# A change to a kernel

A Trainium2 kernel in raw Bass. Each change is traced through the code before it is run; then its result is given, and at the end why.

## The inputs

The reference program's inputs, by name, type and shape:

~~~text
L0_attn_x: float32 [16, 512, 256]
L0_attn_ln0_w: float32 [256]
L0_attn_ln0_b: float32 [256]
L0_attn_ln1_w: float32 [4, 256]
L0_attn_ln1_b: float32 [4, 256]
L0_attn_ln2_w: float32 [4, 256]
L0_attn_ln2_b: float32 [4, 256]
L0_attn_time_decay: float32 [4, 256]
L0_attn_time_first: float32 [4, 256]
L0_attn_tmk: float32 [4, 256]
L0_attn_tmv: float32 [4, 256]
L0_attn_tmr: float32 [4, 256]
L0_attn_Wk: float32 [4, 256, 256]
L0_attn_Wv: float32 [4, 256, 256]
L0_attn_Wr: float32 [4, 256, 256]
L0_attn_Wo: float32 [4, 256, 256]
L0_attn_cmk: float32 [4, 256]
L0_attn_cmr: float32 [4, 256]
L0_attn_Wck: float32 [4, 1024, 256]
L0_attn_Wcv: float32 [4, 256, 1024]
L0_attn_Wcr: float32 [4, 256, 256]
L0_ffn_Wc: float32 [256, 32, 4]
L0_ffn_bc: float32 [32, 4]
L0_ffn_W1: float32 [32, 4, 256, 32]
L0_ffn_b1: float32 [32, 4, 32]
L0_ffn_W2: float32 [32, 4, 256, 32]
L0_ffn_b2: float32 [32, 4, 256]
~~~

## The kernel

This version passes the check below. Lines that stand in the diff are not repeated here, as marked.

~~~python
import concourse.bass as bass
from concourse import mybir
from contextlib import ExitStack
F32 = mybir.dt.float32
ALU = mybir.AluOpType
ACT = mybir.ActivationFunctionType
AX = mybir.AxisListType
P = 128
SEQS, T, C, F = 16, 512, 256, 1024
LAYERS = 4
CB, FB, TT = C // P, F // P, T // P
STEPS = LAYERS * SEQS
EPS = 1e-5
NEG = -1e38
(LN1W, LN1B, LN2W, LN2B, DECAY, FIRST, TMK, TMV, TMR, CMK, CMR) = range(11)
NPAR = 11
G = 32
E_, S_, EF = 32, 4, 32
ES = E_ * S_
CH = 2
CHUNKS = SEQS // CH
CTT = CH * TT
NG = CH * T // G
def rwkv_moe(nc, x_in, ln0, par_in, kvr_in, wo_in, wck_in, wcr_in, wcv_in, ident_in,
             wc_in, bctie_in, w1_in, b1_in, w2_in, b2_in, out):
    outer = ExitStack()
    with outer:
        x = outer.enter_context(nc.sbuf_tensor("x", [P, SEQS, TT, C], F32))
        ident = outer.enter_context(nc.sbuf_tensor("ident", [P, P], F32))
        eps_pow = outer.enter_context(nc.sbuf_tensor("eps_pow", [P, CTT], F32))
# ... lines 31 to 36 stand in the diff
def first_norms(nc, x, ident, eps_pow, x_in, ln0, ident_in):
    ctx = ExitStack()
    with ctx:
        def sb(name, shape):
            return ctx.enter_context(nc.sbuf_tensor(name, shape, F32))
        def sem(name):
            return ctx.enter_context(nc.semaphore(name))
        ln0_sb = sb("ln0_sb", [P, 2, C])
        spare = sb("spare0", [P, 1])
        st = sb("st", [P, TT, 6])
        mv = sb("mv", [P, TT, 2])
        ve = sb("ve", [P, TT])
        rstd = sb("rstd", [P, TT])
        x_loaded = [sem("x_even_loaded"), sem("x_odd_loaded")]
        const_loaded, const_set = sem("const_loaded"), sem("const_set")
        stats_done, aggr_done, var_done, rstd_done, norm_done = (
            sem("stats_done"), sem("aggr_done"), sem("var_done"), sem("rstd_done"), sem("norm_done"))
        scaled = sem("scaled")
        block = ctx.enter_context(nc.Block())
        @block.sync
        def _(sp):
            sp.dma_start(ln0_sb[:], ln0.unsqueeze(0).to_broadcast([P, 2, C])).then_inc(const_loaded, 16)
            sp.dma_start(ident[:], ident_in).then_inc(const_loaded, 16)
            def load(s, odd):
                sp.dma_start(x[:, bass.ds(s, 1), :, :].rearrange("p s t c -> p (s t) c"),
                             x_in[bass.ds(s, 1)].rearrange("s (t p) c -> p (s t) c", p=P)).then_inc(x_loaded[odd], 16)
            load(0, 0)
            load(1, 1)
            with sp.Fori(1, SEQS // 2) as pair:
                for odd in range(2):
                    s = 2 * pair
                    sp.wait_ge(stats_done, 2 * (s + odd) - 3)
                    load(s + odd, odd)
            sp.wait_ge(const_loaded, 32)
        @block.gpsimd
        def _(pool):
            pool.memset(eps_pow[:], -0.5).then_inc(const_set, 1)
            pool.wait_ge(const_set, 1)
            with pool.Fori(0, 2 * SEQS) as n:
                pool.wait_ge(var_done, n + 1)
                pool.tensor_tensor(rstd[:], ve[:], eps_pow[:, 0:TT], ALU.pow).then_inc(rstd_done, 1)
        @block.vector
        def _(dve):
            dve.wait_ge(const_loaded, 32)
            with dve.Fori(0, SEQS // 2) as pair:
                for odd in range(2):
                    s = 2 * pair + odd
                    xs = x[:, bass.ds(s, 1), :, :].rearrange("p s t c -> p (s t) c")
                    held(dve, spare[:], x_loaded[odd], 16 * pair + 16)
                    for r in range(2):
                        if r:
                            held(dve, spare[:], norm_done, 2 * s + 1)
                        for t in range(TT):
                            last = dve.bn_stats(st[:, t, :], xs[:, t, :])
                        last.then_inc(stats_done, 1)
                        held(dve, spare[:], stats_done, 2 * s + r + 1)
                        for t in range(TT):
                            last = dve.bn_aggr(mv[:, t, :], st[:, t, :])
                        last.then_inc(aggr_done, 1)
                        dve.wait_ge(aggr_done, 2 * s + r + 1)
                        dve.tensor_scalar(ve[:], mv[:, :, 1], EPS, None, ALU.add).then_inc(var_done, 1)
                        dve.wait_ge(rstd_done, 2 * s + r + 1)
                        for t in range(TT):
                            last = dve.tensor_scalar(xs[:, t, :], xs[:, t, :], mv[:, t, 0:1], rstd[:, t:t + 1],
                                                     ALU.subtract, ALU.mult)
                        last.then_inc(norm_done, 1)
                    dve.wait_ge(norm_done, 2 * s + 2)
                    dve.tensor_tensor(xs, xs, ln0_sb[:, 0:1, :].to_broadcast([P, TT, C]), ALU.mult).then_inc(scaled, 1)
                    dve.wait_ge(scaled, s + 1)
                    dve.tensor_tensor(xs, xs, ln0_sb[:, 1:2, :].to_broadcast([P, TT, C]), ALU.add)
def layers(nc, x, ident, eps_pow, par_in, kvr_in, wo_in, wck_in, wcr_in, wcv_in):
    ctx = ExitStack()
    with ctx:
        def sb(name, shape):
            return ctx.enter_context(nc.sbuf_tensor(name, shape, F32))
        def sem(name):
            return ctx.enter_context(nc.semaphore(name))
        U = [P, CB, T]
        spare = sb("spare1", [P, 1])
        par = sb("par", [P, NPAR, LAYERS, CB])
        kvr_w = sb("kvr_w", [P, 3, CB, C])
        wo_w = sb("wo_w", [P, CB, C])
        wck_w = sb("wck_w", [P, CB, F])
        wcr_w = sb("wcr_w", [P, CB, C])
        wcv_w = sb("wcv_w", [P, FB, C])
        st = [sb(f"st{a}", [P, TT, 6]) for a in range(2)]
        mv = [sb(f"mv{a}", [P, TT, 2]) for a in range(2)]
        ve = [sb(f"ve{a}", [P, TT]) for a in range(2)]
        rstd = [sb(f"rstd{a}", [P, TT]) for a in range(2)]
        xd = [sb(f"xd{a}", U) for a in range(2)]
        h = [sb(f"h{a}", [P, CB, T + 1]) for a in range(2)]
        xk, xv, xr = sb("xk", U), sb("xv", U), sb("xr", U)
        xk2, xr2 = sb("xk2", U), sb("xr2", U)
        kf = sb("kf", [P, FB, T])
        th2 = sb("th2", [P, TT * C])
        k_sb, v_sb, th = sb("k_sb", U), sb("v_sb", U), sb("th", U)
        pp = sb("pp", [P, CB, T + 1])
        aa = sb("aa", [P, CB, T + 1])
        bb = sb("bb", [P, CB, T + 1])
        e1b, e2b = sb("e1b", U), sb("e2b", U)
        nd = sb("nd", U)
        e12 = sb("e12", [P, 2, CB, T])
        m1, rw = sb("m1", U), sb("rw", U)
        pairs = [ctx.enter_context(nc.psum_tensor(f"pair{a}", [P, 2, 512], F32)) for a in range(4)]
        par_loaded, par_exp, par_ready = sem("par_loaded"), sem("par_exp"), sem("par_ready")
        edges = sem("edges")
        kvr_loaded, wo_loaded, ck_loaded, cv_loaded = sem("kvr_loaded"), sem("wo_loaded"), sem("ck_loaded"), sem("cv_loaded")
        stats = [sem("stats1"), sem("stats2")]
        aggr = [sem("aggr1"), sem("aggr2")]
        var = [sem("var1"), sem("var2")]
        rs = [sem("rstd1_ready"), sem("rstd2_ready")]
        xn = [sem("xn1"), sem("xn2")]
        tr = [sem("tr1"), sem("tr2")]
        hs = [sem("h1_ready"), sem("h2_ready")]
        ds_ = [sem("d1_ready"), sem("d2_ready")]
        mixed1, mixed2 = sem("mixed1"), sem("mixed2")
        k_done, v_done, r_done = sem("k_done"), sem("v_done"), sem("r_done")
        k_copied, v_copied, th_ready = sem("k_copied"), sem("v_copied"), sem("th_ready")
        pp_ready, e1_arg, e2_arg = sem("pp_ready"), sem("e1_arg"), sem("e2_arg")
        nd_ready, e12_arg, e12_ready = sem("nd_ready"), sem("e12_arg"), sem("e12_ready")
        e1b_ready, e2b_ready, ev_ready = sem("e1b_ready"), sem("e2b_ready"), sem("ev_ready")
        states = sem("states")
        m1_ready, m2_ready, m3_ready = sem("m1_ready"), sem("m2_ready"), sem("m3_ready")
        num_ready, den_ready, ln_ready, rden_ready = sem("num_ready"), sem("den_ready"), sem("ln_ready"), sem("rden_ready")
        gated, rw_ready = sem("gated"), sem("rw_ready")
        wo_done, x_mid = sem("wo_done"), sem("x_mid")
        cr_done, th2_ready = sem("cr_done"), sem("th2_ready")
        ck_done, relu_done, kf_ready = sem("ck_done"), sem("relu_done"), sem("kf_ready")
        cv_done, gated2, x_done = sem("cv_done"), sem("gated2"), sem("x_done")
# ... lines 166 to 172 stand in the diff
        def seq(n):
            return x[:, bass.ds(n % SEQS, 1), :, :].rearrange("p s t c -> p (s t) c")
        def col(which, n, cb):
            return par[:, which, bass.ds(n // SEQS, 1), cb]
# ... lines 177 to 194 stand in the diff
                for j, m in enumerate(blocks):
                    for cb in range(CB):
                        last = pe.matmul(pair[:, j, :], w[:, cb, m * P:(m + 1) * P], inp[:, cb, :],
                                         start=cb == 0, stop=cb == CB - 1)
                last.then_inc(done, 1)
            def token_major(pair, inp, w, nb, done):
                for t in range(TT):
                    for b in range(nb):
                        last = pe.matmul(pair[:, t // 2, (t % 2) * C:(t % 2 + 1) * C], inp[:, b, t * P:(t + 1) * P],
# ... lines 204 to 210 stand in the diff
                        last = pe.transpose(pair[:, cb, t * P:(t + 1) * P], xt[:, t, cb * P:(cb + 1) * P], ident[:])
                last.then_inc(tr[a], 1)
# ... lines 213 to 354 stand in the diff
                    power(0, i + 1)
                    diff(0, i + 1)
            power(0, 0)
            diff(0, 0)
            pipeline(pool, step)
        @block.vector
        def _(dve):
            def norm_stats(a, n):
                xs = seq(n)
                for t in range(TT):
                    last = dve.bn_stats(st[a][:, t, :], xs[:, t, :])
                last.then_inc(stats[a], 1)
                held(dve, spare[:], stats[a], n + 1)
# ... lines 368 to 379 stand in the diff
                last.then_inc(xn[a], 1)
            def mix(dst, a, which, n, ready):
                for cb in range(CB):
                    last = dve.scalar_tensor_tensor(dst[:, cb, :], xd[a][:, cb, :], col(which, n, cb), h[a][:, cb, 0:T],
# ... lines 384 to 392 stand in the diff
            def step(i, now, prev, nxt):
# ... lines 394 to 406 stand in the diff
                    last.then_inc(pp_ready, 1)
# ... lines 408 to 483 stand in the diff
            mix1(0, False)
            pipeline(dve, step)
def experts(nc, x, ident, eps_pow, x_in, wc_in, bctie_in, w1_in, b1_in, w2_in, b2_in, out):
    ctx = ExitStack()
    with ctx:
        def sb(name, shape):
            return ctx.enter_context(nc.sbuf_tensor(name, shape, F32))
        def sem(name):
            return ctx.enter_context(nc.semaphore(name))
        spare = sb("spare2", [P, 1])
        wc = sb("wc", [P, CB, ES])
        bct = sb("bct", [P, 1 + T])
        w1 = sb("w1", [P, CB, ES, EF])
        w2 = sb("w2", [P, E_, C])
        b1 = sb("b1", [P, E_])
        b2 = sb("b2", [P, C])
        st, mv = sb("st_e", [P, CTT, 6]), sb("mv_e", [P, CTT, 2])
        ve, rstd = sb("ve_e", [P, CTT]), sb("rstd_e", [P, CTT])
        xo = sb("xo", [P, CTT, C])
        xnT = sb("xnT", [P, CB, T])
        lg = sb("lg", [P, CH, T])
        gmax = sb("gmax", [P, CH, T // G])
        pT = sb("pT", [P, 2, ES])
        big = sb("big", [P, CB * ES * NG])
        perm_x = big[:].rearrange("p (cb es n) -> p cb es n", cb=CB, es=ES)
        res_t = big[:].rearrange("p (n cb es) -> p n cb es", cb=CB, es=ES)
        inner = sb("inner", [P, E_, NG])
        res = sb("res", [P, 2, C])
        ps_lg = ctx.enter_context(nc.psum_tensor("ps_lg", [P, 2, 512], F32))
        ps_a = ctx.enter_context(nc.psum_tensor("ps_a", [P, 4, 512], F32))
        ps_o = ctx.enter_context(nc.psum_tensor("ps_o", [P, 2, 512], F32))
        loaded, xo_loaded, x1_done = sem("loaded"), sem("xo_loaded"), sem("x1_done")
        stats, aggr, var, rs, xn = sem("stats_e"), sem("aggr_e"), sem("var_e"), sem("rs_e"), sem("xn_e")
        trd, xT, lgd, lgs, gm, perm = sem("trd"), sem("xT"), sem("lgd"), sem("lgs"), sem("gm"), sem("perm")
        pTd, pTc, gat, gatc = sem("pTd"), sem("pTc"), sem("gat"), sem("gatc")
        w1d, b1d, inn = sem("w1d"), sem("b1d"), sem("inn")
        w2d, resT, rtd, rc, od, fin, stored = (sem("w2d"), sem("resT"), sem("rtd"), sem("rc"), sem("od"), sem("fin"),
                                               sem("stored"))
        block = ctx.enter_context(nc.Block())
        def rows(c):
            return x[:, bass.ds(c * CH, CH), :, :].rearrange("p s t c -> p (s t) c")
        W1G = 16
        W2E = 512 // (CB * NG)
        @block.sync
# ... lines 528 to 573 stand in the diff
                            es = (q * W1G + e) * S_ + s
                            for cb in range(CB):
                                last = pe.matmul(ps_a[EF * s:EF * s + EF, q, e * NG:(e + 1) * NG], w1[:, cb, es, :],
                                                 perm_x[:, cb, es, :], start=cb == 0, stop=cb == CB - 1,
                                                 tile_position=(0, EF * s))
                    last.then_inc(w1d, 1)
# ... lines 580 to 587 stand in the diff
                                last = pe.matmul(ps_a[:, s, (j * CB + cb) * NG:(j * CB + cb + 1) * NG],
                                                 w2[EF * s:EF * s + EF, q * W2E + j, cb * P:(cb + 1) * P],
                                                 inner[EF * s:EF * s + EF, q * W2E + j, :], start=True, stop=True,
                                                 tile_position=(EF * s, 0))
# ... lines 592 to 633 stand in the diff
                    last = dve.bn_stats(st[:, t, :], xs[:, t, :])
                last.then_inc(stats, 1)
                held(dve, spare[:], stats, c + 1)
# ... lines 637 to 678 stand in the diff
                            ps_a[:, s, :].rearrange("p (e cb n) -> p e cb n", e=W2E, cb=CB))
# ... lines 680 to 691 stand in the diff
    import concourse.bacc as bacc
    from concourse.bass_utils import run_bass_kernel_spmd
    a = {n: np.asarray(v) for n, v in inputs.items()}
    f = np.float32
    def cols(v):
        return v.reshape(LAYERS, CB, P).transpose(2, 0, 1)
    def rows(v, nb):
        l, o, i = v.shape
        return v.transpose(0, 2, 1).reshape(l, nb, P, o).transpose(0, 2, 1, 3).reshape(l, P, nb * o)
    L0 = {n[8:]: v for n, v in a.items() if n.startswith("L0_attn_")}
    names = ["ln1_w", "ln1_b", "ln2_w", "ln2_b", "time_decay", "time_first", "tmk", "tmv", "tmr", "cmk", "cmr"]
    arrays = {
        "x_in": L0["x"],
        "ln0": np.stack([L0["ln0_w"], L0["ln0_b"]]),
        "par_in": np.stack([cols(L0[n]) for n in names], axis=1),
        "kvr_in": np.concatenate([rows(L0[n], CB) for n in ("Wk", "Wv", "Wr")], axis=2),
        "wo_in": rows(L0["Wo"], CB),
        "wck_in": rows(L0["Wck"], CB),
        "wcr_in": rows(L0["Wcr"], CB),
        "wcv_in": rows(L0["Wcv"], FB),
        "ident_in": np.eye(P, dtype=f),
        "wc_in": a["L0_ffn_Wc"].reshape(CB, P, ES).transpose(1, 0, 2),
        "bctie_in": np.concatenate([a["L0_ffn_bc"].reshape(ES, 1),
                                    np.broadcast_to(np.tile(np.linspace(0.0, 1e-6, G, dtype=f), T // G), (ES, T))], axis=1),
        "w1_in": a["L0_ffn_W1"].reshape(ES, CB, P, EF).transpose(2, 1, 0, 3),
        "b1_in": a["L0_ffn_b1"].transpose(1, 2, 0).reshape(S_ * EF, E_),
        "w2_in": a["L0_ffn_W2"].transpose(1, 3, 0, 2).reshape(S_ * EF, E_, C),
        "b2_in": a["L0_ffn_b2"].reshape(ES, C),
    }
    nc = bacc.Bacc("TRN2", target_bir_lowering=False, num_devices=1)
    args = {}
    for n, v in arrays.items():
        arrays[n] = v = np.ascontiguousarray(v)
        args[n] = nc.dram_tensor(n, v.shape, mybir.dt.from_np(v.dtype), kind="ExternalInput").ap()
    args["out"] = nc.dram_tensor("out", (SEQS, T, C), F32, kind="ExternalOutput").ap()
    rwkv_moe(nc, **args)
    r = run_bass_kernel_spmd(nc, [arrays], core_ids=[0])
    return r.results[0]["out"]
~~~

## The check

Each version is built for the chip and then run in the instruction-level simulator with its race detector on. The run must end, and the outputs must be finite and agree with the reference within bounds. A version can fail by a data race, a semaphore race, a deadlock, NaN or inf, wrong values, a read of memory that it has not written, or a refusal by the build. The simulator fills memory that was never written with NaN and refuses most reads of bytes that still belong to an earlier tile. The race detector takes semaphore waits and drains, with what follows from them, as order. Queue order serves between TensorE's matmuls and transposes, except in the row-tile case below; on another engine it does not order a compute instruction's write after an earlier compute instruction's read, whatever the distance. It also counts as data races, when nothing orders them, two engines on one PSUM bank and 32-partition quadrant, reads included; two matmuls from different row tiles of one tiling mode into one bank and quadrant; and two Pool instructions in which different Q7 cores both read or both write the same 16 partitions, the cores being counted from each operand's start partition. A wait on an engine's compute instruction covers its earlier compute instructions. Most reads of SBUF or PSUM bytes last written under another tensor's name are refused, padding included.

## Change 1, to the kernel above

~~~diff
--- before.py
+++ after.py
@@ -31,6 +31,9 @@
         first_norms(nc, x, ident, eps_pow, x_in, ln0, ident_in)
         layers(nc, x, ident, eps_pow, par_in, kvr_in, wo_in, wck_in, wcr_in, wcv_in)
         experts(nc, x, ident, eps_pow, x_in, wc_in, bctie_in, w1_in, b1_in, w2_in, b2_in, out)
+def need(engine, sem, count):
+    if not isinstance(count, int) or count > 0:
+        engine.wait_ge(sem, count)
 def held(dve, spare, sem, count):
     dve.wait_ge(sem, count)
     dve.memset(spare, 0.0)
@@ -166,7 +169,8 @@
         block = ctx.enter_context(nc.Block())
         def pipeline(engine, step):
             step(0, True, False, True)
-            with engine.Fori(1, STEPS - 1) as i:
+            step(1, True, True, True)
+            with engine.Fori(2, STEPS - 1) as i:
                 step(i, True, True, True)
             step(STEPS - 1, True, True, False)
             step(STEPS, False, True, False)
@@ -177,18 +181,21 @@
         @block.sync
         def _(sp):
             sp.dma_start(par[:], par_in).then_inc(par_loaded, 16)
-            with sp.Fori(0, LAYERS) as l:
+            def load(l):
                 def layer(t):
                     return t[bass.ds(l, 1)].rearrange("l p n -> (l p) n")
-                sp.wait_ge(r_done, SEQS * l)
+                need(sp, r_done, SEQS * l)
                 sp.dma_start(kvr_w[:].rearrange("p a b c -> p (a b c)"), layer(kvr_in)).then_inc(kvr_loaded, 16)
-                sp.wait_ge(wo_done, SEQS * l)
+                need(sp, wo_done, SEQS * l)
                 sp.dma_start(wo_w[:].rearrange("p b c -> p (b c)"), layer(wo_in)).then_inc(wo_loaded, 16)
-                sp.wait_ge(ck_done, 4 * SEQS * l)
+                need(sp, ck_done, 4 * SEQS * l)
                 sp.dma_start(wcr_w[:].rearrange("p b c -> p (b c)"), layer(wcr_in)).then_inc(ck_loaded, 16)
                 sp.dma_start(wck_w[:].rearrange("p b c -> p (b c)"), layer(wck_in)).then_inc(ck_loaded, 16)
-                sp.wait_ge(cv_done, SEQS * l)
+                need(sp, cv_done, SEQS * l)
                 sp.dma_start(wcv_w[:].rearrange("p b c -> p (b c)"), layer(wcv_in)).then_inc(cv_loaded, 16)
+            load(0)
+            with sp.Fori(1, LAYERS) as l:
+                load(l)
         @block.tensor
         def _(pe):
             def channel_major(pair, w, inp, blocks, done):
@@ -204,7 +211,7 @@
                                          w[:, b, :], start=b == 0, stop=b == nb - 1)
                 last.then_inc(done, 1)
             def transposes(pair, a, n):
-                pe.wait_ge(xn[a], n + 1)
+                need(pe, xn[a], n + 1)
                 xt = xd[a][:].rearrange("p a b -> p (a b)").rearrange("p (t c) -> p t c", t=TT)
                 for cb in range(CB):
                     for t in range(TT):
@@ -213,142 +220,142 @@
             def step(i, now, prev, nxt):
                 m = i - 1
                 if now:
-                    pe.wait_ge(kvr_loaded, 16 * (i // SEQS) + 16)
+                    need(pe, kvr_loaded, 16 * (i // SEQS) + 16)
                     if prev:
-                        pe.wait_ge(relu_done, 4 * m)
-                        pe.wait_ge(k_copied, i)
-                    pe.wait_ge(mixed1, 3 * i + 1)
+                        need(pe, relu_done, 4 * m)
+                        need(pe, k_copied, i)
+                    need(pe, mixed1, 3 * i + 1)
                     channel_major(pairs[0], kvr_w[:, 0], xk, range(CB), k_done)
-                    pe.wait_ge(mixed1, 3 * i + 2)
+                    need(pe, mixed1, 3 * i + 2)
                     channel_major(pairs[1], kvr_w[:, 1], xv, range(CB), v_done)
                     if prev:
-                        pe.wait_ge(x_done, m)
-                        pe.wait_ge(th_ready, i)
-                    pe.wait_ge(mixed1, 3 * i + 3)
+                        need(pe, x_done, m)
+                        need(pe, th_ready, i)
+                    need(pe, mixed1, 3 * i + 3)
                     channel_major(pairs[2], kvr_w[:, 2], xr, range(CB), r_done)
                 if prev:
                     transposes(pairs[3], 1, m)
                     if now:
-                        pe.wait_ge(k_copied, i + 1)
+                        need(pe, k_copied, i + 1)
                     else:
-                        pe.wait_ge(relu_done, 4 * m)
-                    pe.wait_ge(ck_loaded, 32 * (m // SEQS) + 32)
-                    pe.wait_ge(mixed2, 2 * m + 1)
+                        need(pe, relu_done, 4 * m)
+                    need(pe, ck_loaded, 32 * (m // SEQS) + 32)
+                    need(pe, mixed2, 2 * m + 1)
                     token_major(pairs[0], xr2, wcr_w, CB, cr_done)
-                    pe.wait_ge(mixed2, 2 * m + 2)
+                    need(pe, mixed2, 2 * m + 2)
                     if now:
-                        pe.wait_ge(v_copied, i + 1)
+                        need(pe, v_copied, i + 1)
                     channel_major(pairs[1], wck_w, xk2, (0, 1), ck_done)
                     if now:
-                        pe.wait_ge(th_ready, i + 1)
+                        need(pe, th_ready, i + 1)
                     else:
-                        pe.wait_ge(x_done, m)
+                        need(pe, x_done, m)
                     channel_major(pairs[2], wck_w, xk2, (2, 3), ck_done)
                     channel_major(pairs[3], wck_w, xk2, (4, 5), ck_done)
-                    pe.wait_ge(th2_ready, m + 1)
+                    need(pe, th2_ready, m + 1)
                     channel_major(pairs[0], wck_w, xk2, (6, 7), ck_done)
                 if nxt:
                     if prev:
-                        pe.wait_ge(relu_done, 4 * m + 1)
+                        need(pe, relu_done, 4 * m + 1)
                     elif now:
-                        pe.wait_ge(v_copied, i + 1)
+                        need(pe, v_copied, i + 1)
                     transposes(pairs[1], 0, i + 1)
                 if prev:
-                    pe.wait_ge(cv_loaded, 16 * (m // SEQS) + 16)
-                    pe.wait_ge(kf_ready, 4 * m + 4)
+                    need(pe, cv_loaded, 16 * (m // SEQS) + 16)
+                    need(pe, kf_ready, 4 * m + 4)
                     token_major(pairs[2], kf, wcv_w, FB, cv_done)
                 if now:
-                    pe.wait_ge(wo_loaded, 16 * (i // SEQS) + 16)
-                    pe.wait_ge(rw_ready, i + 1)
+                    need(pe, wo_loaded, 16 * (i // SEQS) + 16)
+                    need(pe, rw_ready, i + 1)
                     token_major(pairs[3], rw, wo_w, CB, wo_done)
             transposes(pairs[1], 0, 0)
             pipeline(pe, step)
         @block.scalar
         def _(act):
             def affine(pair, a, n, ready):
-                act.wait_ge(tr[a], n + 1)
+                need(act, tr[a], n + 1)
                 if a:
-                    act.wait_ge(mixed2, 2 * n)
+                    need(act, mixed2, 2 * n)
                 else:
-                    act.wait_ge(mixed1, 3 * n)
+                    need(act, mixed1, 3 * n)
                 wi, bi = (LN2W, LN2B) if a else (LN1W, LN1B)
                 for cb in range(CB):
                     last = act.activation(h[a][:, cb, 1:], pair[:, cb, :], ACT.Identity,
                                           bias=col(bi, n, cb), scale=col(wi, n, cb))
                 last.then_inc(ready, 1)
             def relu(m, j):
-                act.wait_ge(ck_done, 4 * m + j + 1)
+                need(act, ck_done, 4 * m + j + 1)
                 if not j:
-                    act.wait_ge(cv_done, m)
+                    need(act, cv_done, m)
                 act.activation(kf[:, 2 * j:2 * j + 2, :], pairs[(j + 1) % 4][:], ACT.Relu).then_inc(relu_done, 1)
             def step(i, now, prev, nxt):
                 m = i - 1
                 if now:
-                    act.wait_ge(k_done, i + 1)
+                    need(act, k_done, i + 1)
                     if prev:
-                        act.wait_ge(rw_ready, i)
+                        need(act, rw_ready, i)
                     act.activation(k_sb[:], pairs[0][:], ACT.Identity).then_inc(k_copied, 1)
-                    act.wait_ge(v_done, i + 1)
+                    need(act, v_done, i + 1)
                     act.activation(v_sb[:], pairs[1][:], ACT.Identity).then_inc(v_copied, 1)
                 if prev:
                     affine(pairs[3], 1, m, hs[1])
                 if now:
-                    act.wait_ge(r_done, i + 1)
+                    need(act, r_done, i + 1)
                     act.activation(th[:], pairs[2][:], ACT.Tanh, scale=0.5).then_inc(th_ready, 1)
                 if prev:
-                    act.wait_ge(cr_done, m + 1)
-                    act.wait_ge(x_done, m)
+                    need(act, cr_done, m + 1)
+                    need(act, x_done, m)
                     act.activation(th2[:], pairs[0][:].rearrange("p a b -> p (a b)"), ACT.Tanh, scale=0.5)\
                        .then_inc(th2_ready, 1)
                 if now:
-                    act.wait_ge(e1_arg, i + 1)
+                    need(act, e1_arg, i + 1)
                     for cb in range(CB):
                         last = act.activation(e1b[:, cb, :], e1b[:, cb, :], ACT.Exp, bias=col(DECAY, i, cb))
                     last.then_inc(e1b_ready, 1)
-                    act.wait_ge(e2_arg, i + 1)
+                    need(act, e2_arg, i + 1)
                     act.activation(e2b[:], e2b[:], ACT.Exp).then_inc(e2b_ready, 1)
                 if prev:
                     relu(m, 0)
                 if now:
-                    act.wait_ge(e12_arg, 2 * i + 2)
+                    need(act, e12_arg, 2 * i + 2)
                     act.activation(e12[:], e12[:], ACT.Exp).then_inc(e12_ready, 1)
                 if prev:
                     relu(m, 1)
                     relu(m, 2)
                     relu(m, 3)
                 if now:
-                    act.wait_ge(den_ready, i + 1)
+                    need(act, den_ready, i + 1)
                     den = e12[:, 0]
                     act.activation(den, den, ACT.Ln).then_inc(ln_ready, 1)
-                    act.wait_ge(ln_ready, i + 1)
+                    need(act, ln_ready, i + 1)
                     act.activation(den, den, ACT.Exp, scale=-1.0).then_inc(rden_ready, 1)
                 if nxt:
                     affine(pairs[1], 0, i + 1, hs[0])
-            act.wait_ge(par_loaded, 16)
+            need(act, par_loaded, 16)
             act.activation(par[:, DECAY], par[:, DECAY], ACT.Exp).then_inc(par_exp, 1)
-            act.wait_ge(par_ready, 1)
-            act.wait_ge(edges, 5)
+            need(act, par_ready, 1)
+            need(act, edges, 5)
             affine(pairs[1], 0, 0, hs[0])
             pipeline(act, step)
         @block.gpsimd
         def _(pool):
             def power(a, n):
-                pool.wait_ge(var[a], n + 1)
+                need(pool, var[a], n + 1)
                 pool.tensor_tensor(rstd[a][:], ve[a][:], eps_pow[:, 0:TT], ALU.pow).then_inc(rs[a], 1)
             def diff(a, n):
-                pool.wait_ge(hs[a], n + 1)
+                need(pool, hs[a], n + 1)
                 pool.tensor_tensor(xd[a][:], h[a][:, :, 1:], h[a][:, :, 0:T], ALU.subtract).then_inc(ds_[a], 1)
             def step(i, now, prev, nxt):
                 m = i - 1
                 if prev:
                     power(1, m)
                 if now:
-                    pool.wait_ge(pp_ready, i + 1)
+                    need(pool, pp_ready, i + 1)
                     pool.tensor_tensor(e1b[:], pp[:, :, 0:T], pp[:, :, 1:], ALU.subtract).then_inc(e1_arg, 1)
                 if prev:
                     diff(1, m)
                     for j in range(4):
-                        pool.wait_ge(relu_done, 4 * m + j + 1)
+                        need(pool, relu_done, 4 * m + j + 1)
                         pool.tensor_tensor(kf[:, 2 * j:2 * j + 2, :], kf[:, 2 * j:2 * j + 2, :],
                                            kf[:, 2 * j:2 * j + 2, :], ALU.mult).then_inc(kf_ready, 1)
                 if nxt:
@@ -368,12 +375,12 @@
                 for t in range(TT):
                     last = dve.bn_aggr(mv[a][:, t, :], st[a][:, t, :])
                 last.then_inc(aggr[a], 1)
-                dve.wait_ge(aggr[a], n + 1)
+                need(dve, aggr[a], n + 1)
                 dve.tensor_scalar(ve[a][:], mv[a][:, :, 1], EPS, None, ALU.add).then_inc(var[a], 1)
             def normalise(a, n):
                 xs = seq(n)
                 xt = xd[a][:].rearrange("p a b -> p (a b)").rearrange("p (t c) -> p t c", t=TT)
-                dve.wait_ge(rs[a], n + 1)
+                need(dve, rs[a], n + 1)
                 for t in range(TT):
                     last = dve.tensor_scalar(xt[:, t, :], xs[:, t, :], mv[a][:, t, 0:1], rstd[a][:, t:t + 1],
                                              ALU.subtract, ALU.mult)
@@ -384,9 +391,9 @@
                                                     ALU.mult, ALU.add)
                 last.then_inc(ready, 1)
             def mix1(n, used):
-                dve.wait_ge(ds_[0], n + 1)
+                need(dve, ds_[0], n + 1)
                 if used:
-                    dve.wait_ge(r_done, n)
+                    need(dve, r_done, n)
                 mix(xk, 0, TMK, n, mixed1)
                 mix(xv, 0, TMV, n, mixed1)
                 mix(xr, 0, TMR, n, mixed1)
@@ -394,13 +401,13 @@
                 m = i - 1
                 if prev:
                     xs = seq(m)
-                    dve.wait_ge(wo_done, m + 1)
+                    need(dve, wo_done, m + 1)
                     pair = pairs[3][:].rearrange("p a (b c) -> p (a b) c", c=C)
                     dve.scalar_tensor_tensor(xs, pair, 0.5, xs, ALU.mult, ALU.add).then_inc(x_mid, 1)
                     held(dve, spare[:], x_mid, m + 1)
                     norm_stats(1, m)
                 if now:
-                    dve.wait_ge(k_copied, i + 1)
+                    need(dve, k_copied, i + 1)
                     for cb in range(CB):
                         last = dve.tensor_tensor_scan(pp[:, cb, 1:], col(DECAY, i, cb).to_broadcast([P, T]), k_sb[:, cb, :],
                                                       NEG, ALU.add, ALU.max)
@@ -408,76 +415,76 @@
                 if prev:
                     normalise(1, m)
                 if now:
-                    dve.wait_ge(pp_ready, i + 1)
+                    need(dve, pp_ready, i + 1)
                     dve.tensor_tensor(e2b[:], k_sb[:], pp[:, :, 1:], ALU.subtract).then_inc(e2_arg, 1)
                     for cb in range(CB):
                         last = dve.scalar_tensor_tensor(nd[:, cb, :], k_sb[:, cb, :], col(FIRST, i, cb), pp[:, cb, 0:T],
                                                         ALU.add, ALU.subtract)
                     last.then_inc(nd_ready, 1)
-                    dve.wait_ge(nd_ready, i + 1)
+                    need(dve, nd_ready, i + 1)
                     dve.tensor_scalar(e12[:, 0], nd[:], -1.0, 0.0, ALU.mult, ALU.min).then_inc(e12_arg, 1)
                     dve.tensor_scalar(e12[:, 1], nd[:], 0.0, None, ALU.min).then_inc(e12_arg, 1)
                 if prev:
-                    dve.wait_ge(ds_[1], m + 1)
+                    need(dve, ds_[1], m + 1)
                     if now:
                         pass
-                    dve.wait_ge(ck_done, 4 * m)
+                    need(dve, ck_done, 4 * m)
                     mix(xr2, 1, CMR, m, mixed2)
                     mix(xk2, 1, CMK, m, mixed2)
                 if now:
-                    dve.wait_ge(e2b_ready, i + 1)
-                    dve.wait_ge(v_copied, i + 1)
-                    dve.wait_ge(e12_arg, 2 * i + 2)
+                    need(dve, e2b_ready, i + 1)
+                    need(dve, v_copied, i + 1)
+                    need(dve, e12_arg, 2 * i + 2)
                     dve.tensor_tensor(nd[:], e2b[:], v_sb[:], ALU.mult).then_inc(ev_ready, 1)
-                    dve.wait_ge(e1b_ready, i + 1)
+                    need(dve, e1b_ready, i + 1)
                     for cb in range(CB):
                         last = dve.tensor_tensor_scan(bb[:, cb, 1:], e1b[:, cb, :], e2b[:, cb, :], 0.0, ALU.mult, ALU.add)
                     last.then_inc(states, 1)
-                    dve.wait_ge(ev_ready, i + 1)
+                    need(dve, ev_ready, i + 1)
                     for cb in range(CB):
                         last = dve.tensor_tensor_scan(aa[:, cb, 1:], e1b[:, cb, :], nd[:, cb, :], 0.0, ALU.mult, ALU.add)
                     last.then_inc(states, 1)
-                    dve.wait_ge(e12_ready, i + 1)
+                    need(dve, e12_ready, i + 1)
                     dve.tensor_tensor(v_sb[:], v_sb[:], e12[:, 1], ALU.mult).then_inc(m2_ready, 1)
-                    dve.wait_ge(states, 2 * i + 2)
+                    need(dve, states, 2 * i + 2)
                     dve.tensor_tensor(m1[:], aa[:, :, 0:T], e12[:, 0], ALU.mult).then_inc(m1_ready, 1)
                     dve.tensor_tensor(e12[:, 0], bb[:, :, 0:T], e12[:, 0], ALU.mult).then_inc(m3_ready, 1)
-                    dve.wait_ge(m1_ready, i + 1)
-                    dve.wait_ge(m2_ready, i + 1)
+                    need(dve, m1_ready, i + 1)
+                    need(dve, m2_ready, i + 1)
                     dve.tensor_tensor(m1[:], m1[:], v_sb[:], ALU.add).then_inc(num_ready, 1)
-                    dve.wait_ge(m3_ready, i + 1)
+                    need(dve, m3_ready, i + 1)
                     dve.tensor_tensor(e12[:, 0], e12[:, 0], e12[:, 1], ALU.add).then_inc(den_ready, 1)
                 if nxt:
                     norm_stats(0, i + 1)
                 if now:
-                    dve.wait_ge(th_ready, i + 1)
-                    dve.wait_ge(num_ready, i + 1)
+                    need(dve, th_ready, i + 1)
+                    need(dve, num_ready, i + 1)
                     dve.scalar_tensor_tensor(m1[:], th[:], 1.0, m1[:], ALU.add, ALU.mult).then_inc(gated, 1)
                 if nxt:
                     normalise(0, i + 1)
                 if now:
-                    dve.wait_ge(rden_ready, i + 1)
-                    dve.wait_ge(gated, i + 1)
+                    need(dve, rden_ready, i + 1)
+                    need(dve, gated, i + 1)
                     if prev:
-                        dve.wait_ge(wo_done, i)
+                        need(dve, wo_done, i)
                     dve.tensor_tensor(rw[:], m1[:], e12[:, 0], ALU.mult).then_inc(rw_ready, 1)
                 if nxt:
                     mix1(i + 1, True)
                 if prev:
                     xs = seq(m)
-                    dve.wait_ge(cv_done, m + 1)
-                    dve.wait_ge(th2_ready, m + 1)
+                    need(dve, cv_done, m + 1)
+                    need(dve, th2_ready, m + 1)
                     t2 = th2[:].rearrange("p (t c) -> p t c", t=TT)
                     pair = pairs[2][:].rearrange("p a (b c) -> p (a b) c", c=C)
                     dve.scalar_tensor_tensor(t2, t2, 1.0, pair, ALU.add, ALU.mult).then_inc(gated2, 1)
-                    dve.wait_ge(gated2, m + 1)
+                    need(dve, gated2, m + 1)
                     dve.scalar_tensor_tensor(xs, t2, 0.5, xs, ALU.mult, ALU.add).then_inc(x_done, 1)
             for a in range(2):
                 dve.memset(h[a][:, :, 0:1], 0.0).then_inc(edges, 1)
             dve.memset(pp[:, :, 0:1], NEG).then_inc(edges, 1)
             dve.memset(aa[:, :, 0:1], 0.0).then_inc(edges, 1)
             dve.memset(bb[:, :, 0:1], 0.0).then_inc(edges, 1)
-            dve.wait_ge(par_exp, 1)
+            need(dve, par_exp, 1)
             dve.tensor_scalar(par[:, DECAY], par[:, DECAY], -1.0, None, ALU.mult).then_inc(par_ready, 1)
             norm_stats(0, 0)
             normalise(0, 0)
@@ -528,46 +535,52 @@
         def _(sp):
             for dst, src in ((wc, wc_in), (bct, bctie_in), (w1, w1_in), (b1, b1_in), (w2, w2_in), (b2, b2_in)):
                 sp.dma_start(dst[:], src).then_inc(loaded, 16)
-            with sp.Fori(0, CHUNKS) as c:
-                sp.wait_ge(gat, CTT * c)
+            def chunk(c):
+                need(sp, gat, CTT * c)
                 sp.dma_start(xo[:], x_in[bass.ds(c * CH, CH)].rearrange("s (t p) c -> p (s t) c", p=P)).then_inc(xo_loaded, 16)
-                sp.wait_ge(fin, CTT * c + CTT)
+                need(sp, fin, CTT * c + CTT)
                 sp.dma_start(out[bass.ds(c * CH, CH)].rearrange("s (t p) c -> p (s t) c", p=P), rows(c)).then_inc(stored, 16)
-            sp.wait_ge(stored, 16 * CHUNKS)
+            chunk(0)
+            with sp.Fori(1, CHUNKS) as c:
+                chunk(c)
+            need(sp, stored, 16 * CHUNKS)
         @block.gpsimd
         def _(pool):
-            with pool.Fori(0, CHUNKS) as c:
-                pool.wait_ge(var, c + 1)
+            def chunk(c):
+                need(pool, var, c + 1)
                 pool.tensor_tensor(rstd[:], ve[:], eps_pow[:, 0:CTT], ALU.pow).then_inc(rs, 1)
+            chunk(0)
+            with pool.Fori(1, CHUNKS) as c:
+                chunk(c)
         @block.tensor
         def _(pe):
-            pe.wait_ge(loaded, 96)
-            with pe.Fori(0, CHUNKS) as c:
-                pe.wait_ge(xn, c + 1)
+            need(pe, loaded, 96)
+            def chunk(c):
+                need(pe, xn, c + 1)
                 for s in range(CH):
                     n = CH * c + s
-                    pe.wait_ge(lgs, n)
+                    need(pe, lgs, n)
                     for cb in range(CB):
                         for t in range(TT):
                             last = pe.transpose(ps_lg[:, cb, t * P:(t + 1) * P], xo[:, s * TT + t, cb * P:(cb + 1) * P], ident[:])
                     last.then_inc(trd, 1)
-                    pe.wait_ge(xT, n + 1)
+                    need(pe, xT, n + 1)
                     for cb in range(CB):
                         last = pe.matmul(ps_lg[:, 0, :], wc[:, cb, :], xnT[:, cb, :], start=cb == 0, stop=cb == CB - 1)
                     last.then_inc(lgd, 1)
-                pe.wait_ge(perm, c + 1)
+                need(pe, perm, c + 1)
                 for t in range(CTT):
                     n = CTT * c + t
-                    pe.wait_ge(pTc, n)
+                    need(pe, pTc, n)
                     pe.transpose(ps_lg[:, 1, 0:P], lg[:, t // TT, (t % TT) * P:(t % TT + 1) * P], ident[:]).then_inc(pTd, 1)
-                    pe.wait_ge(pTc, n + 1)
-                    pe.wait_ge(gatc, n)
+                    need(pe, pTc, n + 1)
+                    need(pe, gatc, n)
                     for g in range(P // G):
                         for cb in range(CB):
                             last = pe.matmul(ps_a[:, g, cb * ES:(cb + 1) * ES], xo[G * g:G * g + G, t, cb * P:(cb + 1) * P],
                                              pT[G * g:G * g + G, 0, :], start=True, stop=True, tile_position=(G * g, 0))
                     last.then_inc(gat, 1)
-                pe.wait_ge(gatc, CTT * c + CTT)
+                need(pe, gatc, CTT * c + CTT)
                 for q in range(E_ // W1G):
                     for e in range(W1G):
                         for s in range(S_):
@@ -580,8 +593,8 @@
                 for q in range(E_ // W2E):
                     n = E_ // W2E * c + q
                     if q == 0:
-                        pe.wait_ge(inn, c + 1)
-                    pe.wait_ge(resT, n)
+                        need(pe, inn, c + 1)
+                    need(pe, resT, n)
                     for j in range(W2E):
                         for s in range(S_):
                             for cb in range(CB):
@@ -592,42 +605,48 @@
                     last.then_inc(w2d, 1)
                 for g in range(NG):
                     n = NG * c + g
-                    pe.wait_ge(rc, n)
+                    need(pe, rc, n)
                     if g == 0:
-                        pe.wait_ge(resT, E_ // W2E * (c + 1))
+                        need(pe, resT, E_ // W2E * (c + 1))
                     for cb in range(CB):
                         last = pe.transpose(ps_lg[:, 1, cb * P:(cb + 1) * P], res_t[:, g, cb, :], ident[:])
                     last.then_inc(rtd, 1)
-                    pe.wait_ge(rc, n + 1)
+                    need(pe, rc, n + 1)
                     t, gg = g // 4, g % 4
                     if gg == 0:
-                        pe.wait_ge(fin, CTT * c + t)
+                        need(pe, fin, CTT * c + t)
                     m = pe.matmul(ps_o[G * gg:G * gg + G, 0, 0:C], lg[:, t // TT, ((t % TT) * 4 + gg) * G:((t % TT) * 4 + gg + 1) * G],
                                   res[:, 0, :], start=True, stop=True, tile_position=(0, G * gg))
                     m.then_inc(od, 1)
+            chunk(0)
+            with pe.Fori(1, CHUNKS) as c:
+                chunk(c)
         @block.scalar
         def _(act):
-            with act.Fori(0, CHUNKS) as c:
+            def chunk(c):
                 for s in range(CH):
                     n = CH * c + s
-                    act.wait_ge(trd, n + 1)
-                    act.wait_ge(lgd, n)
+                    need(act, trd, n + 1)
+                    need(act, lgd, n)
                     act.activation(xnT[:], ps_lg[:], ACT.Identity).then_inc(xT, 1)
                 for t in range(CTT):
                     n = CTT * c + t
-                    act.wait_ge(gat, n + 1)
+                    need(act, gat, n + 1)
                     if t == 0:
-                        act.wait_ge(rtd, NG * c)
+                        need(act, rtd, NG * c)
                     for cb in range(CB):
                         last = act.activation(perm_x[:, cb, :, 4 * t:4 * t + 4],
                                               ps_a[:, :, cb * ES:(cb + 1) * ES].rearrange("p g es -> p es g"), ACT.Identity)
                     last.then_inc(gatc, 1)
+            chunk(0)
+            with act.Fori(1, CHUNKS) as c:
+                chunk(c)
         @block.vector
         def _(dve):
-            dve.wait_ge(loaded, 96)
-            with dve.Fori(0, CHUNKS) as c:
+            need(dve, loaded, 96)
+            def chunk(c):
                 xs = rows(c)
-                dve.wait_ge(xo_loaded, 16 * c + 16)
+                need(dve, xo_loaded, 16 * c + 16)
                 dve.tensor_tensor(xs, xs, xo[:], ALU.add).then_inc(x1_done, 1)
                 held(dve, spare[:], x1_done, c + 1)
                 for t in range(CTT):
@@ -637,42 +656,42 @@
                 for t in range(CTT):
                     last = dve.bn_aggr(mv[:, t, :], st[:, t, :])
                 last.then_inc(aggr, 1)
-                dve.wait_ge(aggr, c + 1)
+                need(dve, aggr, c + 1)
                 dve.tensor_scalar(ve[:], mv[:, :, 1], EPS, None, ALU.add).then_inc(var, 1)
-                dve.wait_ge(rs, c + 1)
+                need(dve, rs, c + 1)
                 for t in range(CTT):
                     last = dve.tensor_scalar(xo[:, t, :], xs[:, t, :], mv[:, t, 0:1], rstd[:, t:t + 1], ALU.subtract, ALU.mult)
                 last.then_inc(xn, 1)
                 for s in range(CH):
                     n = CH * c + s
-                    dve.wait_ge(lgd, n + 1)
+                    need(dve, lgd, n + 1)
                     if s == 0:
-                        dve.wait_ge(od, NG * c)
+                        need(dve, od, NG * c)
                     dve.scalar_tensor_tensor(lg[:, s, :], ps_lg[:, 0, :], bct[:, 0:1], bct[:, 1:], ALU.add, ALU.add)\
                        .then_inc(lgs, 1)
-                    dve.wait_ge(lgs, n + 1)
+                    need(dve, lgs, n + 1)
                     l3 = lg[:, s, :].rearrange("p (n t) -> p n t", t=G)
                     dve.tensor_reduce(gmax[:, s, :], l3, AX.X, ALU.max).then_inc(gm, 1)
-                    dve.wait_ge(gm, n + 1)
+                    need(dve, gm, n + 1)
                     last = dve.tensor_tensor(l3, l3, gmax[:, s, :].unsqueeze(2).to_broadcast([P, T // G, G]), ALU.is_equal)
                 last.then_inc(perm, 1)
                 for t in range(CTT):
                     n = CTT * c + t
-                    dve.wait_ge(pTd, n + 1)
-                    dve.wait_ge(gat, n)
+                    need(dve, pTd, n + 1)
+                    need(dve, gat, n)
                     dve.tensor_copy(pT[:, 0, :], ps_lg[:, 1, 0:P]).then_inc(pTc, 1)
                 for q in range(E_ // W1G):
                     n = E_ // W1G * c + q
-                    dve.wait_ge(w1d, n + 1)
+                    need(dve, w1d, n + 1)
                     i3 = inner[:, q * W1G:(q + 1) * W1G, :]
                     dve.tensor_tensor(i3, ps_a[:, q, :].rearrange("p (e n) -> p e n", e=W1G),
                                       b1[:, q * W1G:(q + 1) * W1G].unsqueeze(2).to_broadcast([P, W1G, NG]), ALU.add)\
                        .then_inc(b1d, 1)
-                dve.wait_ge(b1d, E_ // W1G * (c + 1))
+                need(dve, b1d, E_ // W1G * (c + 1))
                 dve.tensor_scalar(inner[:], inner[:], 0.0, None, ALU.max).then_inc(inn, 1)
                 for q in range(E_ // W2E):
                     n = E_ // W2E * c + q
-                    dve.wait_ge(w2d, n + 1)
+                    need(dve, w2d, n + 1)
                     for s in range(S_):
                         last = dve.tensor_copy(
                             res_t[:, :, :, q * W2E * S_ + s:(q + 1) * W2E * S_:S_].rearrange("p n cb e -> p e cb n"),
@@ -680,12 +699,12 @@
                     last.then_inc(resT, 1)
                 for g in range(NG):
                     n = NG * c + g
-                    dve.wait_ge(rtd, n + 1)
-                    dve.wait_ge(od, n)
+                    need(dve, rtd, n + 1)
+                    need(dve, od, n)
                     dve.tensor_tensor(res[:, 0, :], ps_lg[:, 1, 0:C], b2[:], ALU.add).then_inc(rc, 1)
                     if g % 4 == 3:
                         t = g // 4
-                        dve.wait_ge(od, n + 1)
+                        need(dve, od, n + 1)
                         dve.tensor_tensor(xs[:, t, :], xs[:, t, :], ps_o[:, 0, 0:C], ALU.add).then_inc(fin, 1)
 def kernel(**inputs):
     import numpy as np
~~~

### Trace

1. The diff in order, without judgement.
 - `need` is added at module level: it emits `engine.wait_ge` unless `count` is a Python int at or below 0.
 - `pipeline` in `layers`: `step(1, True, True, True)` is called explicitly and the loop becomes `Fori(2, STEPS - 1)`.
 - `layers` sync: the loop body becomes `load(l)`, with `load(0)` and then `Fori(1, LAYERS)`. Touches r_done, wo_done, ck_done, cv_done and the weight buffers.
 - `layers` tensor, scalar, gpsimd and vector: `wait_ge` becomes `need`, with the same semaphores and counts.
 - `experts` sync, gpsimd, tensor and scalar: the loop body becomes `def chunk(c)`, followed by `chunk(0)` and `Fori(1, CHUNKS)`.
 - `experts` vector: `with dve.Fori(0, CHUNKS) as c:` becomes `def chunk(c):`, and waits become `need`.

2. `need`. Does a skipped wait lose an order? It skips only int counts of 0 or less, and a semaphore that only rises from zero satisfies `wait_ge(sem, 0)` at once, whatever any other engine has done. Such a wait orders nothing. Register expressions are not ints, so `not isinstance(count, int)` keeps their waits. `held` still calls `dve.wait_ge` directly, and its memset is kept. No edge is lost.

3. `pipeline`. STEPS is 4 * 16 = 64. Before: step 0, loop 1..62, step 63, step 64. After: step 0, step 1, loop 2..62, step 63, step 64. Both cover the same 65 steps with the same flags. At i = 1, m = 0: `need(pe, relu_done, 0)` and `need(pe, x_done, 0)` vanish, while `k_copied >= 1`, `th_ready >= 1` and `mixed1 >= 4, 5, 6` remain. At i = 30 the counts are expressions as before (k_copied 30, relu_done 116). At i = 63, m = 62: relu_done 248, positive and kept. Static indices: `n // SEQS` is 0 for n = 1 and `bass.ds(0, 1)` was already formed by `step(0)`. All four engines go through `pipeline`, so their step counts agree.

4. `layers` sync. `load(0)` skips its four zero waits and starts the five weight loads. The loop then takes l = 1, 2, 3: at l = 1 it waits r_done 16, wo_done 16, ck_done 64, cv_done 16; at l = 3 it waits 48, 48, 192, 48. The increments per step are 1 for r_done, wo_done and cv_done, and 4 for ck_done, so 16 steps give those counts. `kvr_loaded` reaches 64 after four loads, as PE needs at step 63 (16 * 3 + 16). The section's trips balance.

5. `experts` sync. CHUNKS = 8, CTT = 8. `chunk(0)` loads `xo` with no wait, then `need(sp, fin, CTT * c + CTT)` waits for fin 8. The loop follows with c = 1..7, waiting gat 8..56 and fin 16..64. The closing wait is stored 128 = 16 * 8. The calls are printed: `chunk(0)` and `with sp.Fori(1, CHUNKS) as c:`.

6. `experts` gpsimd, tensor and scalar. Each has the printed lines `chunk(0)`, `with ....Fori(1, CHUNKS) as c:` and `chunk(c)` at the level of its `def chunk`. Pool's first instruction waits var 1; PE waits loaded 96 and then `need(pe, xn, c + 1)`, which is xn 1; ACT waits `need(act, trd, n + 1)`, which is trd 1. These are positive ints, so they are emitted.

7. `experts` vector. Is `chunk` called here? The opening lines are `need(dve, loaded, 96)` and `def chunk(c):`. The body runs through the last hunk, `@@ -680,12 +699,12 @@`, which ends with `dve.tensor_tensor(xs[:, t, :], xs[:, t, :], ps_o[:, 0, 0:C], ALU.add).then_inc(fin, 1)` and is followed immediately by the context line `def kernel(**inputs):`. No `chunk(0)` and no `Fori` stands between them.

8. Could the call lie in an unprinted line? Every added line is in the diff. The hunk at 637 has an offset of 19 (-637, +656), and the last hunk has the same offset (-680, +699) with 12 lines on both sides, so nothing is added between or inside them. On the scalar queue, by contrast, three added call lines are printed. The body of the vector `chunk` is therefore defined and never traced: in `experts` the vector queue holds only the wait for loaded 96.

9. Consequence, with real values. The increments missing are x1_done, stats, aggr, var, xn, lgs, gm, perm, pTc, b1d, inn, resT, rc and fin, all made only by vector lines in this block.
 - SP loads `xo` (xo_loaded 16) and stops at fin >= 8, with fin at 0.
 - Pool stops at var >= 1, with var at 0.
 - PE passes loaded 96, then stops at xn >= 1, with xn at 0.
 - ACT stops at trd >= 1; PE would raise trd only after xn.
 - DVE passes loaded 96 and reaches the end of the block.
 No remaining instruction raises any of these, so four engines wait for ever. The Trainium skill's page on debugging hangs names an unsatisfiable set of semaphore waits as a usual cause of a kernel hang.

10. Could another failure come first? In `experts`, before the stall, only the six weight loads and the first `xo` load run, each into a buffer of its own tensor; no compute reads anything there. `first_norms` is untouched and `layers` keeps its orders by steps 2 to 4. The `def` with an unused body is valid Python, so tracing proceeds. In `experts`, no unwritten read, no bad index and no PSUM access precedes the stall; `out` is never stored either, but the run does not reach its end.

11. Forecast. The peeled loops and dropped zero waits should keep their orders, but the vector engine's `chunk` in `experts` lacks its calls. On every schedule PE, Pool, ACT and SP are expected to block in the first chunk, whether the build or the simulator reports it. This is certain and met first, so a deadlock is forecast.

Verdict before the run: it deadlocks (chance of passing: 2 in 100).

### Result

The version deadlocked.

~~~text
DeadlockException: Deadlock detected!
simulate(): machine quiescent with 42 timeline(s) still parked — deadlock:
  core 0 I-1760: parked on SemWait { wait: SyncWait { sync_type: semaphore, id: 197, ant_name: Some("fin"), wait_mode: sem_ge_imm, wait_value: Some(8), wait_reg: None }, receive_overhead_ns: 0 }
  core 0 I-1792: parked on SemWait { wait: SyncWait { sync_type: semaphore, id: 176, ant_name: Some("var_e"), wait_mode: sem_ge_imm, wait_value: Some(1), wait_reg: None }, receive_overhead_ns: 35 }
  core 0 I-1808: parked on SemWait { wait: SyncWait { sync_type: semaphore, id: 178, ant_name: Some("xn_e"), wait_mode: sem_ge_imm, wait_value: Some(1), wait_reg: None }, receive_overhead_ns: 29 }
~~~

## Trying a fix

Steps 7 to 9 of the trace found this fault: the vector engine's `chunk` in `experts` is never called. The message's three printed waits, `fin` for 8, `var_e` for 1 and `xn_e` for 1, are those of SP, Pool and PE there.

~~~diff
--- before.py
+++ after.py
@@ -707,4 +707,7 @@
                         need(dve, od, n + 1)
                         dve.tensor_tensor(xs[:, t, :], xs[:, t, :], ps_o[:, 0, 0:C], ALU.add).then_inc(fin, 1)
+            chunk(0)
+            with dve.Fori(1, CHUNKS) as c:
+                chunk(c)
 def kernel(**inputs):
     import numpy as np
~~~

The calls restore chunks 0 to 7 on the vector queue, so `xn`, `var` and `fin` rise with the other engines' counts, `fin` to 64 in all. In `chunk(0)` only waits for zero fall away, such as `od` and `gat` at n = 0. The vector body has not been run with a Python int before, so a build refusal there or a fault in `experts` could still be hidden; both look unlikely, since the other queues already trace their bodies so. Chance of passing: 93 in 100.

The patched version passed the check.

The pass confirms that the missing calls were the fault and that the check finds no further fault behind them in `experts`; the patched version was not run on a chip. The patch cures the fault: it adds the vector engine's work and no order beyond the body's own waits. It gives up no part of the change, and the other printed `chunk` and `load` functions have their calls. No hunk was tested alone.

## Why change 1 failed

The deciding rule comes from the code: a Python function that is not called emits no instructions. Before the change, `with dve.Fori(0, CHUNKS) as c:` both traced the body and ran it for every chunk, so no separate call was needed.

A chip would be expected to hang too: the Trainium skill's page on debugging hangs lists unsatisfiable semaphore waits among the usual causes of a kernel hang. A chip run of the failing version was not made.

The trace in hindsight. The forecast was right. Step 7 decided it, by finding no call after the vector body, and step 8 excluded a hidden one. Step 9's stops of SP, Pool and PE are the printed waits; its `trd` 1 for the scalar engine follows from the code and is not printed. The patched version keeps the peeled `pipeline`, the split loops and the dropped zero waits, so its pass bears out steps 2 to 6 for the simulator, taken together.

To carry over. When loop bodies are turned into local functions on several engines, check that each engine's block calls its function for the peeled trip and in the remaining loop. A function that is defined and not called removes that engine's increments, and a wait on them that no other instruction satisfies hangs.
